# A change to a kernel

A Trainium2 kernel in raw Bass. Each change is traced through the code before it is run; then its result is given, and at the end why.

## The inputs

From the reference program:

~~~python
kernel_name = 'mk_xattn_seq_d2_seqx_r4_06a0a1'
~~~

The reference program's inputs, by name, type and shape:

~~~text
x: float32 [8, 100, 512]
ctx_2048: float32 [8, 361, 512]
mask_BxS2_bf1: bool [8, 361]
L0_xattn_ln1_scale: float32 [512]
L0_xattn_ln1_offset: float32 [512]
L0_xattn_wq1: float32 [512, 2048]
L0_xattn_bq1: float32 [2048]
L0_xattn_wk1: float32 [512, 2048]
L0_xattn_bk1: float32 [2048]
L0_xattn_wv1: float32 [512, 2048]
L0_xattn_bv1: float32 [2048]
L0_xattn_wo1: float32 [2048, 512]
L0_xattn_bo1: float32 [512]
L0_xattn_bias_k1: float32 [1, 1, 16, 128]
L0_xattn_bias_v1: float32 [1, 1, 16, 128]
L0_xattn_ln2_scale: float32 [512]
L0_xattn_ln2_offset: float32 [512]
L0_xattn_wq2: float32 [512, 2048]
L0_xattn_bq2: float32 [2048]
L0_xattn_wk2: float32 [512, 2048]
L0_xattn_bk2: float32 [2048]
L0_xattn_wv2: float32 [512, 2048]
L0_xattn_bv2: float32 [2048]
L0_xattn_wo2: float32 [2048, 512]
L0_xattn_bo2: float32 [512]
L0_xattn_bias_k2: float32 [1, 1, 16, 128]
L0_xattn_bias_v2: float32 [1, 1, 16, 128]
L0_xattn_ln_mlp_scale: float32 [512]
L0_xattn_ln_mlp_offset: float32 [512]
L0_xattn_w_fc1: float32 [512, 2048]
L0_xattn_b_fc1: float32 [2048]
L0_xattn_w_fc2: float32 [2048, 512]
L0_xattn_b_fc2: float32 [512]
L1_xattn_ln1_w: float32 [512]
L1_xattn_ln1_b: float32 [512]
L1_xattn_q_w: float32 [512, 512]
L1_xattn_q_b: float32 [512]
L1_xattn_k_w: float32 [512, 512]
L1_xattn_k_b: float32 [512]
L1_xattn_v_w: float32 [512, 512]
L1_xattn_v_b: float32 [512]
L1_xattn_cproj_w: float32 [512, 512]
L1_xattn_cproj_b: float32 [512]
L1_xattn_ln2_w: float32 [512]
L1_xattn_ln2_b: float32 [512]
L1_xattn_fc_w: float32 [512, 2048]
L1_xattn_fc_b: float32 [2048]
L1_xattn_proj_w: float32 [2048, 512]
L1_xattn_proj_b: float32 [512]
~~~

## The kernel

This version passes the check below. Parts that the changes do not touch are left out, as marked.

~~~python
import itertools
from contextlib import ExitStack
import concourse.bass as bass
from concourse import mybir
ALU = mybir.AluOpType
ACT = mybir.ActivationFunctionType
F32 = mybir.dt.float32
F32R = mybir.dt.float32r
U8 = mybir.dt.uint8
P = 128
BATCH, LQ, LK, D = 8, 100, 361, 512
NB = BATCH // 2
ROWS = NB * LQ
LT = LK + 1
DC = D // P
TC = 3
TK = [P, P, LT - 2 * P]
PW = TC * P
HEADS = 16
HG = 4
HD1 = 32
FF = 16
# ... lines 23 to 26 left out
GN = 16
NU = GN * 16
NTAIL = 11
LAG = 3
PB = 3
STAGE = 3
MS = 4
MB = 3
NF = 2 * FF
NS = 2 * 16
NU1 = NS * HG
NAT, TRA = TC * D, DC * LT
CTXW = 3072
HALF_T = TRA // 2
# ... lines 41 to 54 left out
def stage_of(G):
    return (G // HG) % 2, (G // HG) // 2
def tails(n):
    G, u = divmod(n, 16)
# ... lines 59 to 66 left out
        elif u in (5, 6):
# ... lines 68 to 86 left out
def mlp_norm_at(m, F, u):
    return MLP_NORM[m].get(F - u)
T_MLP = [270, 350]
T_ATT1 = 304
def job_list():
# ... lines 92 to 100 stand in the diff
                add(16 * G + 11 + h // 2, "q", G + 1, h)
                add(16 * G + 13 + h, "k", G + 1, h)
            if G + 1 < GN:
                add(16 * G + 14 + h, "v", G, h)
# ... lines 105 to 113 left out
    for f in range(1, NF):
        if f + 2 <= NF - 1:
            add(T_MLP[0] + f - 1, "a", f + 2)
# ... lines 117 to 127 stand in the diff
        add(T_MLP[1] + f - 1, "b", F + f)
    return [(due, key) for due, _, key in sorted(jobs)]
JOBS = job_list()
JOB = {key: j for j, (_, key) in enumerate(JOBS)}
IN_W1 = {("a", 1): 0, ("b", 0): 1, ("a", 2): 2, **{("1c", 1, j): j for j in range(4)}}
# ... lines 133 to 140 stand in the diff
    G, k = divmod(un, 16)
    return 16 * G + (7 + k if k < 12 else 19)
def natural_load_step(un):
# ... lines 144 to 151 left out
for i_ in range(2, 4 * GN):
# ... lines 153 to 158 stand in the diff
    col = column_table()
    norms = [("L0_xattn_ln1_scale", "L0_xattn_ln1_offset"), ("L0_xattn_ln2_scale", "L0_xattn_ln2_offset"),
             ("L0_xattn_ln_mlp_scale", "L0_xattn_ln_mlp_offset"), ("L1_xattn_ln1_w", "L1_xattn_ln1_b"),
             ("L1_xattn_ln2_w", "L1_xattn_ln2_b")]
# ... lines 163 to 169 stand in the diff
        def sb(name, shape, dt, at=None, skip=0):
# ... lines 171 to 183 left out
        qT = sb("qT", [P, 2, HG * ROWS], F32R)
        hT0 = sb("hT", [P, 2, DC * ROWS], F32R)
        xT = sb("xT", [P, 2, DC * ROWS], F32)
        kring = sb("kring", [P, HG, 2, D], F32R)
        mring = sb("mring", [P, MS, 2, D], F32R)
        stage = sb("stage", [P, STAGE, D], F32)
        ctxT = sb("ctxT", [P, 2, 2, TRA], F32R)
# ... lines 191 to 202 left out
        stat = sb("stat", [P, 16], F32)
        nmax, denom, rden, eps = stat[:, 0:4], stat[:, 4:8], stat[:, 8:12], stat[:, 12:13]
        ctxT_raw = sb("ctxT_raw", [P, 2, 2, TRA], F32, place["ctxT"])
        ctxN_raw = sb("ctxN_raw", [P, DC, 2, PW], F32, place["ctxN"])
        hT1 = sb("hT1", [P, 2, DC * ROWS], F32R, place["qT"])
        HT = [hT0, hT1]
# ... lines 209 to 219 left out
        q3 = sb("q3", [3 * HD1, 2, HG, 4 * LQ], F32R, place["U"])
        k3 = sb("k3", [3 * HD1, 2, HG, LT], F32R, place["U"], 12800)
        v1 = sb("v1", [P, 2, 2, TC * D], F32R, place["U"], 25600)
# ... lines 223 to 229 stand in the diff
        V_BANK = [5, 6, 7, 5]
        O_LAST = [5, 6, 7, 4]
        ACC = [2, 3, 4, 7]
# ... lines 233 to 237 left out
        def sem(name):
            return ctx.enter_context(nc.semaphore(name))
        S.cols_in = sem("cols_in")
        S.ident_cleared = sem("ident_cleared")
        S.ident_ready = sem("ident_ready")
        S.mean_ready = sem("mean_ready")
        S.prob_cleared = sem("prob_cleared")
        S.extra_a = sem("extra_a")
        S.extra_ready = sem("extra_ready")
        S.eps_ready = sem("eps_ready")
        S.w_hi = sem("w_hi")
        S.wb_hi = sem("wb_hi")
        S.w_ready = sem("w_ready")
        S.q_mm = sem("q_mm")
        S.k_mm = sem("k_mm")
        S.s_mm = sem("s_mm")
        S.t_mm = sem("t_mm")
        S.u_mm = sem("u_mm")
        S.v_mm = sem("v_mm")
        S.o_mm = sem("o_mm")
        S.q_hi = sem("q_hi")
        S.q_lo = sem("q_lo")
        S.k_hi = sem("k_hi")
        S.k_lo = sem("k_lo")
        S.k_col = sem("k_col")
        S.nm_ready = sem("nm_ready")
        S.exp_ready = sem("exp_ready")
        S.rden_ready = sem("rden_ready")
        S.p_ready = sem("p_ready")
        S.pt_hi = sem("pt_hi")
        S.pt_lo = sem("pt_lo")
        S.p0_copied = sem("p0_copied")
        S.u_hi = sem("u_hi")
        S.u_lo = sem("u_lo")
        S.v_tmp = sem("v_tmp")
        S.v_hi = sem("v_hi")
        S.v_lo = sem("v_lo")
        S.x_add = sem("x_add")
        S.ln_sum = sem("ln_sum")
        S.ln_mean = sem("ln_mean")
        S.ln_cent = sem("ln_cent")
        S.ln_sq = sem("ln_sq")
        S.ln_ss = sem("ln_ss")
        S.ln_var = sem("ln_var")
        S.ln_std = sem("ln_std")
        S.ln_rstd = sem("ln_rstd")
        S.ln_cs = sem("ln_cs")
        S.ln_y = sem("ln_y")
        S.ln_hi = sem("ln_hi")
        S.ln_lo = sem("ln_lo")
        S.up_mm = sem("up_mm")
        S.dn_mm = sem("dn_mm")
        S.m_mm = sem("m_mm")
        S.m_gelu = sem("m_gelu")
        S.m_hi = sem("m_hi")
        S.m_lo = sem("m_lo")
        S.m_add = sem("m_add")
        S.q1_mm = sem("q1_mm")
        S.q1_hi = sem("q1_hi")
        S.q1_lo = sem("q1_lo")
        S.p1_cleared = sem("p1_cleared")
        S.mask_a = sem("mask_a")
        S.mask_ready = sem("mask_ready")
        S.k1_mm = sem("k1_mm")
        S.k1_hi = sem("k1_hi")
        S.k1_lo = sem("k1_lo")
        S.v1_mm = sem("v1_mm")
        S.v1_hi = sem("v1_hi")
        S.v1_lo = sem("v1_lo")
        S.s1_mm = sem("s1_mm")
        S.nm1_ready = sem("nm1_ready")
        S.exp1_ready = sem("exp1_ready")
        S.rden1_ready = sem("rden1_ready")
        S.p1_ready = sem("p1_ready")
        S.p1_act = sem("p1_act")
        S.t1_mm = sem("t1_mm")
        S.pt1_hi = sem("pt1_hi")
        S.pt1_lo = sem("pt1_lo")
        S.a_mm = sem("a_mm")
# ... lines 317 to 323 stand in the diff
        S.k1w_hi = sem("k1w_hi")
        S.k1w_lo = sem("k1w_lo")
        S.v1w_in = sem("v1w_in")
        S.v1w_hi = sem("v1w_hi")
        S.v1w_lo = sem("v1w_lo")
        S.c_mm = sem("c_mm")
        S.c_add = sem("c_add")
        S.cT_hi = sem("cT_hi")
# ... lines 332 to 340 stand in the diff
        S.qs_out = [sem(f"qs_out{k}") for k in range(2)]
        S.qm_in = [sem(f"qm_in{k}") for k in range(2)]
        S.out_saved = [sem(f"out_saved{k}") for k in range(2)]
        def f32(ap):
            return ap.bitcast(F32)
        def two(t):
            return [t[:, p_] for p_ in range(2)]
        def place_of(key):
            if key in IN_W1:
                return two(w1[:, IN_W1[key]])
            if key[0] == "k":
                return two(kring[:, key[2]])
            return two(mring[:, M_AT[key] % MS])
        def w_cols(key, c):
            return [w[:, c * P:(c + 1) * P] for w in place_of(key)]
        def released(key):
            kind = key[0]
            if kind == "q":
                return S.q_mm, HG * key[1] + key[2] + 1
            if kind == "v":
                return S.v_mm, HG * key[1] + key[2] + 1
            if kind == "o":
                return S.o_mm, DC * key[1] + DC
            if kind == "a":
                return S.up_mm, key[1] + 1
            if kind == "b":
                return S.dn_mm, key[1] + 1
            if kind == "1q":
                return S.q1_mm, 4 + key[1] + 1
            return S.c_mm, DC
# ... lines 371 to 377 left out
        def hT_c(hT, p_, c):
            return hT[:, p_, c * ROWS:(c + 1) * ROWS]
# ... lines 380 to 393 left out
        def head_col(name, G, h):
            layer = stage_of(G)[1]
            k = col[f"L0_xattn_{name}{layer + 1}"] + HG * (G % HG) + h
            return cols[:, k:k + 1]
        def col_c(name, c):
# ... lines 399 to 410 stand in the diff
            if li < 6:
# ... lines 412 to 414 left out
            return S.c_add, DC * (li - 7)
# ... lines 416 to 422 stand in the diff
            if Q < 4:
                return Q % 2, 32 * (Q // 2)
# ... lines 425 to 430 stand in the diff
        S_CPROJ = NS // 2 + BEHIND + 1
# ... lines 432 to 454 left out
        def _(sp):
            loaded = [0]
            def load_jobs(upto):
                for j in range(loaded[0], min(upto, len(JOBS))):
                    if j >= STAGE:
# ... lines 460 to 474 stand in the diff
                if un >= DC:
                    sp.wait_ge(S.u_mm, un - DC + 1)
                sp.dma_start(ctxN_raw[:, c, 1, :], T["ctx"][stage_of(G)[0] * NB + b, :, c * PW:(c + 1) * PW])\
# ... lines 478 to 485 left out
            def save_q(Q):
                half, j = divmod(Q, 4)
# ... lines 488 to 506 left out
            def load_k(s):
# ... lines 508 to 510 left out
                else:
                    sp.wait_ge(S.o_mm, DC * GN)
# ... lines 513 to 535 stand in the diff
                sp.wait_ge(S.up_mm, 3)
                sp.wait_ge(S.dn_mm, 1)
                for j in range(4):
                    sp.dma_start(w1_raw[:, j, 1, :], T["1v"][j]).then_inc(S.v1w_in, 16)
            def load_keys_weight():
                sp.wait_ge(S.k_mm, NU)
                for j in range(4):
                    sp.dma_start(kring_raw[:, j, 1, :], T["1k"][j]).then_inc(S.k1w_in, 16)
            def load_mask(b):
                if b < 2:
                    sp.wait_ge(S.v_tmp, HG * GN)
                else:
                    sp.wait_ge(S.mask_ready, b - 1)
                sp.dma_start(mask_u8[0:LQ, b % 2, 0:LK], T["mask"][b:b + 1, :].broadcast_to([LQ, LK]))\
                    .then_inc(S.mask_in[b % 2], 16)
# ... lines 551 to 557 stand in the diff
            load_jobs(STAGE)
            load_jobs(STAGE + 2)
            load_ctxT(1)
            load_jobs(len([key for due, key in JOBS if due < 0]))
            for c in range(DC):
                load_ctxN(c)
# ... lines 564 to 569 stand in the diff
                    if un >= DC:
                        load_ctxN(un)
                if n % 4 == 3 and 0 <= n // 4 - 1 < 4 * GN:
# ... lines 573 to 593 left out
            load_q(1)
# ... lines 595 to 602 stand in the diff
                    load_ctxT(4 * GN + s // 4 + 2)
                if s % 4 == 2 and s // 4 + 2 < BATCH:
                    load_mask(s // 4 + 2)
                if s - 1 - S_Q1 in range(4):
# ... lines 607 to 616 stand in the diff
                    save_out(0, F - FF)
            load_jobs(len(JOBS))
# ... lines 619 to 623 left out
        def _(pool):
# ... lines 625 to 628 left out
            def place_free(key):
                kind = key[0]
# ... lines 631 to 637 left out
                elif M_AT[key] >= MS:
                    pool.wait_ge(*released(IN_M[M_AT[key] - MS]))
            def split(j):
                key = JOBS[j][1]
                src = stage[:, j % STAGE, :]
# ... lines 643 to 649 stand in the diff
                    pool.wait_ge(S.w_hi, POOL_HIGH[j])
                nc.gpsimd.tensor_tensor(lo, src, f32(hi), ALU.subtract).then_inc(S.w_ready, 1)
            def convert_mask(b):
                if b < 2:
                    pool.wait_ge(S.v_lo, HG * GN)
# ... lines 655 to 658 left out
                nc.gpsimd.tensor_scalar(mask, mask_u8[0:LQ, b % 2, 0:LK], 1.0, 1.0, ALU.mult, ALU.mult)\
# ... lines 660 to 675 stand in the diff
                if lnb_free(li):
                    pool.wait_ge(*lnb_free(li))
                dst = lnb[:, 0, :]
                nc.gpsimd.tensor_tensor(dst, x_c(half, 0), x_c(half, 1), ALU.add).then_inc(S.ln_sum, 1)
                for c in (2, 3):
                    pool.wait_ge(S.ln_sum, 3 * li + c - 4)
                    nc.gpsimd.tensor_tensor(dst, dst, x_c(half, c), ALU.add).then_inc(S.ln_sum, 1)
            def norm_square_sum(li):
# ... lines 684 to 687 left out
                for c in (2, 3):
                    pool.wait_ge(S.ln_sq, DC * li + c + 1)
                    pool.wait_ge(S.ln_ss, 3 * li + c - 4)
                    nc.gpsimd.tensor_tensor(dst, dst, ln_q[k][:, c, :], ALU.add).then_inc(S.ln_ss, 1)
            def norm_scale(li):
                k = norm_buffer(li)
                pool.wait_ge(S.ln_rstd, 2 * li + 2)
                for c in range(DC):
                    y = ln_c[k][:, c, :]
# ... lines 697 to 703 stand in the diff
            extra += [(s7 + 0.3, 0, norm_sum, 7), (s7 + 2.9, 0, norm_square_sum, 7), (s7 + 6.6, 0, norm_scale, 7),
                      (s8 + 0.95, 0, norm_sum, 8),
                      (s8 + 4.6, 0, norm_square_sum, 8), (s8 + 8.6, 0, norm_scale, 8)]
# ... lines 707 to 714 left out
        def _(pe):
            def split_mms(dst, parts_l, parts_r, first, last):
                order = [(0, 0), (0, 1), (1, 0)]
                for k, (a, b) in enumerate(order):
                    mm = pe.matmul(dst, parts_l[a], parts_r[b], start=first and k == 0,
                                   stop=last and k == len(order) - 1)
                return mm
            def tile_ready(key):
                pe.wait_ge(S.w_ready, JOB[key] + 1)
            def norm_ready(li):
# ... lines 725 to 732 stand in the diff
                for c in range(DC):
                    pe.wait_ge(S.ln_sq, c + 1)
                    mm = pe.matmul(bank[T_BANK][:, 0:ROWS], mean_w[:], ln_q[0][:, c, :], start=c == 0, stop=c == DC - 1)
                mm.then_inc(S.ln_var, 1)
            def norm_mean(li):
                pe.wait_ge(S.ln_sum, 3 * li)
                if li <= 4:
                    pe.wait_ge(S.q_lo, HG * HG * li)
# ... lines 741 to 748 left out
            def queries(G, h):
# ... lines 750 to 765 stand in the diff
                G, b, h = n // 16, n % 16 // HG, n % HG
                i = n // HG
                key = ("k", G, h)
                if b == 0:
                    tile_ready(key)
                if n >= 2:
                    pe.wait_ge(S.k_lo, n - 1)
                for c in range(DC):
                    if h == 0 and c % 2 == 0:
                        pe.wait_ge(S.cT_hi, 2 * i + c // 2 + 1)
                        pe.wait_ge(S.cT_lo, 2 * i + c // 2 + 1)
                    mm = split_mms(bank[n % 2][:, 0:LT], w_cols(key, c), ctxT_c(i, c), c == 0, c == DC - 1)
                mm.then_inc(S.k_mm, 1)
# ... lines 779 to 791 left out
            def turn(n):
# ... lines 793 to 795 left out
                for t in range(TC):
                    mm = pe.transpose(bank[T_BANK][:, t * LQ:(t + 1) * LQ], prob[0:LQ, n % PB, t * P:(t + 1) * P],
                                      ident[0:LQ, 0:LQ])
                mm.then_inc(S.t_mm, 1)
            def value_sums(G, k):
                un = 16 * G + k
# ... lines 802 to 805 left out
                pe.wait_ge(S.cN_hi, un + 1)
# ... lines 807 to 812 stand in the diff
                    K = TK[t]
                    mm = split_mms(bank[U_BANK[c % 2]][:, 0:ROWS],
                                   [ctxN[0:K, c, p_, t * P:(t + 1) * P] for p_ in range(2)],
                                   [pT[0:K, b % 2, p_, t * ROWS:(t + 1) * ROWS] for p_ in range(2)],
                                   t == 0, t == TC - 1)
                mm.then_inc(S.u_mm, 1)
            def values(G, h):
# ... lines 820 to 830 left out
                for c in range(DC):
                    mm = split_mms(bank[V_BANK[h]][:, 0:ROWS], w_cols(key, c), [u_head(p_, c, h) for p_ in range(2)],
                                   c == 0, c == DC - 1)
                mm.then_inc(S.v_mm, 1)
            def project(G, c):
                for h in range(HG):
# ... lines 837 to 849 left out
                    mm = split_mms(o_bank(G, c)[:, 0:ROWS], w_cols(key, c), [v_out(p_, h) for p_ in range(2)],
                                   h == 0, h == HG - 1)
                mm.then_inc(S.o_mm, 1)
            def up(f):
# ... lines 854 to 861 left out
                elif f == 2:
                    pe.wait_ge(S.x_add, DC * GN - 2)
                elif f == NF + 2:
                    pe.wait_ge(S.v1_lo, BATCH * TC)
                else:
                    pe.wait_ge(S.m_gelu, f - MB + 1)
# ... lines 868 to 874 stand in the diff
                mm.then_inc(S.up_mm, 1)
            def down(f):
# ... lines 877 to 880 left out
                if f == 0:
                    pe.wait_ge(S.nm_ready, NU)
# ... lines 883 to 888 left out
                for c in range(DC):
                    mm = split_mms(bank[ACC[c]][:, 0:ROWS], w_cols(key, c), gelu_parts(f),
# ... lines 891 to 894 left out
            def queries1(Q):
                half, j = divmod(Q, 4)
# ... lines 897 to 904 left out
                for c in range(DC):
                    mm = split_mms(q1_bank(Q), w_cols(key, c), [hT_c(hT0, 0, c), hT_c(hT0, 1, c)], c == 0, c == DC - 1)
                mm.then_inc(S.q1_mm, 1)
            def values1(b, t, chunks):
                i = 4 * GN + b
                if chunks[0] == 0:
# ... lines 911 to 914 left out
                    elif b == 0:
# ... lines 916 to 923 stand in the diff
                if c == DC - 1:
                    mm.then_inc(S.v1_mm, 1)
            def keys1(s, chunks):
                b, j = divmod(s, 4)
                i = 4 * GN + b
                if chunks[0] == 0:
                    if b == 0:
# ... lines 931 to 938 stand in the diff
                        pe.wait_ge(S.k1_lo, s)
                for c in chunks:
                    w = [kring[:, j, p_, c * P:(c + 1) * P] for p_ in range(2)]
                    mm = split_mms(bank[K1_BANK][:, 0:LT], w, ctxT_c(i, c), c == 0, c == DC - 1)
                if c == DC - 1:
                    mm.then_inc(S.k1_mm, 1)
# ... lines 945 to 968 left out
            def value_sums1(s, t):
# ... lines 970 to 978 left out
                mm = split_mms(bank[A1_BANK][:, 0:ROWS],
# ... lines 980 to 984 left out
            def project1(half, c):
                if c == 0:
                    for j in range(4):
                        tile_ready(("1c", half, j))
                    pe.wait_ge(S.at_in, (half + 1) * 16 * 64)
                    if half == 0:
                        pe.wait_ge(S.q1_lo, 8)
                    else:
                        pe.wait_ge(S.y_lo, NS)
                else:
# ... lines 995 to 1011 stand in the diff
                if LAG <= n < NU + LAG:
                    turn(n - LAG)
                if n == NU + 4:
# ... lines 1015 to 1084 left out
        def _(act):
            def high(dst, src, bias=0.0):
                return nc.scalar.activation(dst, src, ACT.Identity, bias=bias)
# ... lines 1088 to 1092 left out
            def norm_scale(li, chunks=range(DC)):
                k = norm_buffer(li)
                for c in chunks:
                    act.wait_ge(S.ln_sq, DC * li + c + 1)
                    nc.scalar.activation(ln_c[k][:, c, :], ln_c[k][:, c, :], ACT.Identity,
                                         scale=col_c(norm_cols(li)[0], c)).then_inc(S.ln_cs, 1)
# ... lines 1099 to 1102 left out
            def norm_high(li, chunks=range(DC)):
                k = norm_buffer(li)
                for c in chunks:
                    act.wait_ge(S.ln_y, DC * li + c + 1)
# ... lines 1107 to 1116 stand in the diff
                r, h = divmod(n, HG)
                act.wait_ge(S.t_mm, n + 1)
                high(p_rows(pT[:, r % 2, 0, :], h), turned(bank[T_BANK])).then_inc(S.pt_hi, 1)
                if h == 0 and r >= 2:
                    act.wait_ge(S.p0_in[(r - 2) % NB], 16 * ((r - 2) // NB + 1))
                high(p0_row[0:1, r % 2, h * LQ:(h + 1) * LQ], bank[T_BANK][0:1, 0:LQ]).then_inc(S.p0_copied, 1)
# ... lines 1123 to 1135 left out
            def gelu_high(f):
                bias, _, gelu = mlp[f // NF]
                act.wait_ge(S.up_mm, f + 1)
                if f == 0:
                    act.wait_ge(S.u_mm, NU)
                elif f == NF:
                    act.wait_ge(S.a_mm, NS - 4)
# ... lines 1143 to 1146 left out
                nc.scalar.activation(g, up_bank(f), gelu, bias=col_c(bias, f % FF))\
# ... lines 1148 to 1158 stand in the diff
                if Q == 0:
                    act.wait_ge(S.ln_lo, DC * 7)
# ... lines 1161 to 1185 left out
                nc.scalar.activation(x, x, ACT.Identity, scale=rden[0:LQ, k:k + 1]).then_inc(S.p1_act, 1)
# ... lines 1187 to 1193 stand in the diff
            def value_weight_high(j):
                act.wait_ge(S.v1w_in, 64)
                high(w1[:, j, 0, :], w1_raw[:, j, 1, :]).then_inc(S.v1w_hi, 1)
            def key_weight_high(j):
                act.wait_ge(S.k1w_in, 64)
                high(kring[:, j, 0, :], kring_raw[:, j, 1, :]).then_inc(S.k1w_hi, 1)
            def context_high(i, halves=(0, 1)):
                act.wait_ge(S.ctxT_in[i % 2], 16 * (i // 2 + 1))
                for k in halves:
                    a = slice(k * HALF_T, (k + 1) * HALF_T)
                    high(ctxT[:, i % 2, 0, a], ctxT_raw[:, i % 2, 1, a]).then_inc(S.cT_hi, 1)
            def natural_high(un):
                c = un % DC
# ... lines 1207 to 1220 stand in the diff
                if 1 <= n <= NU:
                    exponent(n - 1)
                if n == NU + 4:
# ... lines 1224 to 1247 left out
                if norm_at(n, VAR_STEP):
                    norm_scale(norm_at(n, VAR_STEP))
                if norm_at(n, 10):
# ... lines 1251 to 1256 stand in the diff
                        key1_high(0)
# ... lines 1258 to 1276 stand in the diff
                query1_high(Q)
# ... lines 1278 to 1323 left out
        def _(dve):
            def low(dst, src, bias, hi):
                return nc.vector.scalar_tensor_tensor(out=dst, in0=src, scalar=bias, in1=f32(hi),
                                                      op0=ALU.add, op1=ALU.subtract)
# ... lines 1328 to 1352 left out
            def norm_square_sum(li):
# ... lines 1354 to 1356 left out
                nc.vector.tensor_tensor(dst, ln_q[k][:, 0, :], ln_q[k][:, 1, :], ALU.add).then_inc(S.ln_ss, 1)
                for c in (2, 3):
                    dve.wait_ge(S.ln_sq, DC * li + c + 1)
                    dve.wait_ge(S.ln_ss, 3 * li + c - 4)
                    nc.vector.tensor_tensor(dst, dst, ln_q[k][:, c, :], ALU.add).then_inc(S.ln_ss, 1)
            def norm_rstd(li, parts=(0, 1)):
                dve.wait_ge(S.ln_std, li + 1)
# ... lines 1364 to 1373 stand in the diff
            def norm_low(li, chunks=range(DC)):
                k = norm_buffer(li)
                for c in chunks:
                    dve.wait_ge(S.ln_hi, DC * li + c + 1)
                    low(hT_c(HT[k], 1, c), ln_c[k][:, c, :], col_c(norm_cols(li)[1], c), hT_c(HT[k], 0, c))\
                        .then_inc(S.ln_lo, 1)
# ... lines 1380 to 1386 stand in the diff
                dve.wait_ge(S.k_hi, n + 1)
                nc.vector.tensor_scalar(kT[:, n % 2, :, 0], f32(extra_k[:, layer, HG * (G % HG) + h, :]), 1.0, None,
                                        ALU.mult).then_inc(S.k_col, 1)
                low(kT[:, n % 2, 1, 1:LT], bank[n % 2][:, 1:LT], head_col("bk", G, h), kT[:, n % 2, 0, 1:LT])\
                    .then_inc(S.k_lo, 1)
# ... lines 1392 to 1501 left out
            def context_low(i, k):
                a = slice(k * HALF_T, (k + 1) * HALF_T)
                dve.wait_ge(S.cT_hi, 2 * i + k + 1)
                rest(ctxT[:, i % 2, 1, a], ctxT_raw[:, i % 2, 1, a], ctxT[:, i % 2, 0, a]).then_inc(S.cT_lo, 1)
            def natural_low(un):
                c = un % DC
                dve.wait_ge(S.cN_hi, un + 1)
                rest(ctxN[:, c, 1, :], ctxN_raw[:, c, 1, :], ctxN[:, c, 0, :]).then_inc(S.cN_lo, 1)
# ... lines 1510 to 1523 stand in the diff
                nc.vector.tensor_copy(extra_k[:, layer, :, 0], cols[:, bk:bk + HEADS]).then_inc(S.extra_a, 1)
                dve.wait_ge(S.extra_a, 1 + layer)
                nc.vector.tensor_tensor(extra_k[:, layer, :, 1], cols[:, bk:bk + HEADS],
# ... lines 1527 to 1539 stand in the diff
                if 1 <= n <= NU:
                    normalise(n - 1)
                if n == NU + 4:
# ... lines 1543 to 1587 left out
            def mlp_steps(m):
                for F in range(NF):
# ... lines 1590 to 1605 left out
                    if mlp_norm_at(m, F, 3):
                        norm_centre(mlp_norm_at(m, F, 3))
                    if mlp_norm_at(m, F, 4):
# ... lines 1609 to 1621 stand in the diff
                query1_low(Q)
# ... lines 1623 to 1707 left out
~~~

## The check

Each version is built for the chip and then run in the instruction-level simulator with its race detector on. The run must end, and the outputs must be finite and agree with the reference within bounds. A version can fail by a data race, a semaphore race, a deadlock, NaN or inf, wrong values, a read of memory that it has not written, or a refusal by the build. The simulator fills memory that was never written with NaN and refuses most reads of bytes that still belong to an earlier tile. The race detector takes semaphore waits and drains, with what follows from them, as order. Queue order serves between TensorE's matmuls and transposes, except in the row-tile case below; on another engine it does not order a compute instruction's write after an earlier compute instruction's read, whatever the distance. It also counts as data races, when nothing orders them, two engines on one PSUM bank and 32-partition quadrant, reads included; two matmuls from different row tiles of one tiling mode into one bank and quadrant; and two Pool instructions in which different Q7 cores both read or both write the same 16 partitions, the cores being counted from each operand's start partition. A wait on an engine's compute instruction covers its earlier compute instructions. Most reads of SBUF or PSUM bytes last written under another tensor's name are refused, padding included.

## Change 1, to the kernel above

~~~diff
--- before.py
+++ after.py
@@ -92,9 +92,8 @@
     jobs = []
     def add(due, *key):
         jobs.append((due, len(jobs), key))
-    for h in range(HG):
-        add(-1, "k", 0, h)
-        add(-1, "q", 0, h)
+    for kind, h in (("k", 0), ("k", 1), ("q", 0), ("k", 2), ("k", 3), ("q", 1), ("q", 2), ("q", 3)):
+        add(-1, kind, 0, h)
     for G in range(GN):
         for h in range(HG):
             if G + 1 < GN:
@@ -117,11 +116,11 @@
         add(T_MLP[0] + f - 1, "b", f)
     for j in range(4):
         add(T_MLP[0] + NF - 2 + j // 2, "1q", j)
-        add(T_ATT1 + 14, "1c", 0, j)
-        add(T_ATT1 + 30, "1c", 1, j)
+        add(T_ATT1 + 12 + j, "1c", 0, j)
+        add(T_ATT1 + 29 + j // 2, "1c", 1, j)
     F = NF
-    for t in (("a", F), ("a", F + 1), ("b", F), ("a", F + 2)):
-        add(T_ATT1 + 20, *t)
+    for k, t in enumerate((("a", F), ("a", F + 1), ("b", F), ("a", F + 2))):
+        add(T_ATT1 + 20 + k, *t)
     for f in range(1, NF):
         if f + 2 < NF:
             add(T_MLP[1] + f - 1, "a", F + f + 2)
@@ -133,8 +132,9 @@
 IN_M = [key for _, key in JOBS if key not in IN_W1 and key[0] != "k"]
 M_AT = {key: i for i, key in enumerate(IN_M)}
 def by_scalar(key):
-    return key[0] == "b" and key[1] % NF > 0
+    return key[0] == "b" and key[1] % NF > 0 or key[0] == "a" and key[1] % NF > 2
 POOL_HIGH = list(itertools.accumulate(not by_scalar(key) for _, key in JOBS))
+SCALAR_HIGH = list(itertools.accumulate(by_scalar(key) for _, key in JOBS))
 def jobs_due(step):
     return sum(due <= step for due, _ in JOBS)
 def sum_step(un):
@@ -153,6 +153,7 @@
     for k_ in range(2):
         CONTEXT_HIGH.setdefault(4 * (i_ - 1) + [1 + k_, 1, 1, 1][(i_ - 1) % 4], []).append((i_, k_))
         CONTEXT_LOW.setdefault(4 * (i_ - 1) + [3, 3, 1 + k_, 1 + k_][(i_ - 1) % 4], []).append((i_, k_))
+SAVED = [4, 5, 6, 7, 20, 21, 22, 23]
 BY_POOL = [1, 2, 3, 4, 7, 8]
 MASK_DUE = [296, 297] + [T_ATT1 + 4 * (b - 1) + 1 for b in range(2, BATCH)]
 def build(nc, T, out):
@@ -163,7 +164,7 @@
     mlp = [("L0_xattn_b_fc1", "L0_xattn_b_fc2", ACT.Gelu),
            ("L1_xattn_fc_b", "L1_xattn_proj_b", ACT.Gelu_apprx_tanh)]
     k_dram = nc.dram_tensor("k_parts", [NS, P, 2, LT], F32, kind="Internal").ap()
-    y_dram = nc.dram_tensor("y_parts", [NS, P, 2, ROWS], F32, kind="Internal").ap()
+    c_dram = nc.dram_tensor("c_parts", [BATCH, P, 2, TRA], F32, kind="Internal").ap()
     q_dram = nc.dram_tensor("q_parts", [BATCH, P, 2, 4, LQ], F32, kind="Internal").ap()
     with ExitStack() as ctx:
         place = {"next": 16512}
@@ -223,7 +224,7 @@
         prob1 = sb("prob1", [P, PB, PW], F32, place["prob"])
         mask_off = sb("mask_off", [P, 2, LT], F32, place["prob"], 4608)
         qs = [sb("qs0", [P, 2, ROWS], F32R, place["lnb"]), sb("qs1", [P, 2, ROWS], F32R, place["prob"], 7520)]
-        attnT, heads_out = qT, qs[1]
+        attnT, heads_out = [qT, hT0], qs[1]
         bank = [ctx.enter_context(nc.psum_tensor(f"bank{i}", [P, 512], F32)) for i in range(8)]
         M_BANK, T_BANK = 5, 4
         U_BANK = [6, 7]
@@ -317,7 +318,6 @@
         S.y_hi = sem("y_hi")
         S.y_lo = sem("y_lo")
         S.at_in = sem("at_in")
-        S.y_out = sem("y_out")
         S.k1_out = [sem(f"k1_out{k}") for k in range(2)]
         S.k3_in = [sem(f"k3_in{k}") for k in range(2)]
         S.k1w_in = sem("k1w_in")
@@ -332,9 +332,12 @@
         S.cT_lo = sem("cT_lo")
         S.cN_hi = sem("cN_hi")
         S.cN_lo = sem("cN_lo")
+        S.x0_in = [sem(f"x0_in{k}") for k in range(2)]
+        S.table_a = sem("table_a")
         S.x_in = [sem(f"x_in{k}") for k in range(2)]
         S.w_in = [sem(f"w_in{k}") for k in range(STAGE)]
         S.ctxT_in = [sem(f"ctxT_in{k}") for k in range(2)]
+        S.ctx_saved = sem("ctx_saved")
         S.ctxN_in = [sem(f"ctxN_in{k}") for k in range(DC)]
         S.p0_in = [sem(f"p0_in{b}") for b in range(NB)]
         S.mask_in = [sem(f"mask_in{k}") for k in range(2)]
@@ -399,12 +402,14 @@
             return cols[:, col[name] + c:col[name] + c + 1]
         def ctxT_c(i, c, t0=0, t1=LT):
             return [ctxT[:, i % 2, p_, c * LT + t0:c * LT + t1] for p_ in range(2)]
+        def parts_in(i):
+            return S.ctxT_in[i % 2], 16 * 2 * GN + 32 * ((i - 4 * GN) // 2 + 1)
         def norm_half(li):
             return li % 2
         def norm_cols(li):
             return norms[li // 2]
         def norm_buffer(li):
-            return 1 if li in (5, 9) else 0
+            return 1 if li in (5, 8) else 0
         def x_complete(li):
             if li < 2:
                 return S.x_in[li], 16
@@ -416,7 +421,7 @@
         def hT_free(li):
             if li <= 4:
                 return S.q_mm, 16 * li
-            return {5: (S.s_mm, NU), 6: (S.up_mm, FF), 7: (S.q1_mm, 4), 8: (S.q1_mm, 8), 9: (S.c_mm, 2 * DC)}[li]
+            return {5: (S.s_mm, NU), 6: (S.up_mm, FF), 7: (S.q1_mm, 4), 8: (S.c_mm, DC), 9: (S.c_mm, 2 * DC)}[li]
         def lnb_free(li):
             return {7: (S.qs_out[0], 64), 8: (S.qs_out[0], 192)}.get(li)
         def qs_of(Q):
@@ -425,6 +430,8 @@
             return 0, 64 + 32 * (Q - 4)
         def o_bank(G, c):
             return bank[O_LAST[c] if G == GN - 1 else M_BANK]
+        def q_bank(G, h):
+            return bank[(V_BANK[h] if G == 0 else M_BANK)][:, 0:ROWS]
         KEYS1 = [[0, 1], [2, 3], [], []]
         VALUES1 = [[], [], [0, 1], [2, 3]]
         AHEAD, BEHIND = 3, 2
@@ -460,15 +467,27 @@
                         sp.wait_ge(S.w_ready, j - STAGE + 1)
                     sp.dma_start(stage[:, j % STAGE, :], source_of(JOBS[j][1])).then_inc(S.w_in[j % STAGE], 16)
                     loaded[0] = j + 1
+            def save_ctxT(i, p_):
+                sp.wait_ge(S.cT_lo, 2 * i + 2)
+                batch = stage_of(i // NB)[0] * NB + i % NB
+                sp.dma_start(c_dram[batch, :, p_], f32(ctxT[:, i % 2, p_, :])).then_inc(S.ctx_saved, 16)
             def load_ctxT(i):
                 if i >= 2:
                     before = i - 2
                     if before < 4 * GN:
                         sp.wait_ge(S.k_mm, HG * before + HG)
+                        if before in SAVED:
+                            sp.wait_ge(S.ctx_saved, 32 * (SAVED.index(before) + 1))
                     else:
                         sp.wait_ge(S.k1_mm, 4 * (before - 4 * GN) + 4)
                         sp.wait_ge(S.v1_mm, TC * (before - 4 * GN) + TC)
-                batch = stage_of(i // NB)[0] * NB + i % NB if i < 4 * GN else i - 4 * GN
+                if i >= 4 * GN:
+                    sp.wait_ge(S.ctx_saved, 32 * BATCH)
+                    for p_ in range(2):
+                        sp.dma_start(f32(ctxT[:, i % 2, p_, :]), c_dram[i - 4 * GN, :, p_])\
+                            .then_inc(S.ctxT_in[i % 2], 16)
+                    return
+                batch = stage_of(i // NB)[0] * NB + i % NB
                 sp.dma_start(ctxT_raw[:, i % 2, 1, :], T["ctx"][batch, :, NAT:NAT + TRA]).then_inc(S.ctxT_in[i % 2], 16)
             def load_ctxN(un):
                 G, b, c = un // 16, un % 16 // DC, un % DC
@@ -513,23 +532,14 @@
                 for k, _, k_part in PARTS3:
                     sp.dma_start(f32(k3[k * HD1:(k + 1) * HD1, s % 2]),
                                  k_dram[s, :, k_part].rearrange("(i r) n -> r i n", i=HG)).then_inc(S.k3_in[s % 2], 16)
-            def save_heads(t):
-                sp.wait_ge(S.y_lo, t + 1)
-                sp.dma_start(y_dram[t], f32(heads_out[:])).then_inc(S.y_out, 16)
-            def load_heads(t):
-                b, j = divmod(t, 4)
-                sp.wait_ge(S.y_out, 16 * (t + 1))
-                if b >= NB:
-                    sp.wait_ge(S.c_mm, DC)
-                for i in range(HG):
-                    r, a = slice(i * HD1, (i + 1) * HD1), j * ROWS + b % NB * LQ
-                    sp.dma_start(f32(attnT[r, :, a:a + LQ]), y_dram[t, r, :, i * LQ:(i + 1) * LQ]).then_inc(S.at_in, 16)
             def move_heads(t):
                 b, j = divmod(t, 4)
                 sp.wait_ge(S.y_lo, t + 1)
+                if b >= NB:
+                    sp.wait_ge(S.q1_mm, 8)
                 for i in range(HG):
                     r, a = slice(i * HD1, (i + 1) * HD1), j * ROWS + b % NB * LQ
-                    sp.dma_start(f32(attnT[r, :, a:a + LQ]), f32(heads_out[r, :, i * LQ:(i + 1) * LQ]))\
+                    sp.dma_start(f32(attnT[b // NB][r, :, a:a + LQ]), f32(heads_out[r, :, i * LQ:(i + 1) * LQ]))\
                         .then_inc(S.at_in, 16)
             def load_values_weight():
                 sp.wait_ge(S.v_tmp, HG * GN)
@@ -551,7 +561,9 @@
             def save_out(half, c):
                 sp.wait_ge(S.m_add, DC * (2 + half) + c + 1)
                 sp.dma_start(out[half, :, c * ROWS:(c + 1) * ROWS], x_c(half, c)).then_inc(S.out_saved[half], 16)
-            sp.dma_start(xT[:, 0], T["x"][0]).then_inc(S.x_in[0], 16)
+            for k in range(2):
+                a = slice(2 * k * ROWS, (2 * k + 2) * ROWS)
+                sp.dma_start(xT[:, 0, a], T["x"][0, :, a]).then_inc(S.x0_in[k], 16)
             load_jobs(1)
             load_ctxT(0)
             sp.dma_start(cols[:], T["cols"]).then_inc(S.cols_in, 16)
@@ -564,6 +576,8 @@
             sp.dma_start(xT[:, 1], T["x"][1]).then_inc(S.x_in[1], 16)
             for n in range(NU + NTAIL):
                 load_jobs(jobs_due(n - 1) + STAGE)
+                if n % 4 in (1, 2) and n // 4 in SAVED:
+                    save_ctxT(n // 4, n % 4 - 1)
                 if n % 4 == 0 and n // 4 + 1 in range(2, 4 * GN):
                     load_ctxT(n // 4 + 1)
                 for un in NATURAL.get(n, ()):
@@ -595,8 +609,6 @@
             for s in range(NS + BEHIND):
                 if s + 1 < NS:
                     load_k(s + 1)
-                if s >= BEHIND + 1:
-                    save_heads(s - BEHIND - 1)
                 if s + AHEAD - 1 < NS:
                     save_k(s + AHEAD - 1)
                 if s % 4 == 1 and s // 4 + 2 < BATCH:
@@ -607,10 +619,9 @@
                     save_q(4 + s - 1 - S_Q1)
                 if s % 4 == 3 and s // 4 + 1 in range(2, BATCH):
                     load_q(s // 4 + 1)
-                if s >= BEHIND + 1:
-                    load_heads(s - BEHIND - 1)
                 load_jobs(jobs_due(T_ATT1 + s - 1) + STAGE)
-            move_heads(NS - 1)
+                if s >= BEHIND:
+                    move_heads(s - BEHIND)
             for F in range(NF):
                 load_jobs(jobs_due(T_MLP[1] + F - 1) + STAGE)
                 if F - FF in range(DC):
@@ -643,7 +654,7 @@
                 hi, lo = place_of(key)
                 pool.wait_ge(S.w_in[j % STAGE], 16 * (j // STAGE + 1))
                 if by_scalar(key):
-                    pool.wait_ge(S.wb_hi, key[1] - key[1] // NF)
+                    pool.wait_ge(S.wb_hi, SCALAR_HIGH[j])
                 else:
                     place_free(key)
                     nc.gpsimd.tensor_scalar(hi, src, 1.0, 1.0, ALU.mult, ALU.mult).then_inc(S.w_hi, 1)
@@ -660,16 +671,6 @@
                     .then_inc(S.mask_a, 1)
                 pool.wait_ge(S.mask_a, b + 1)
                 nc.gpsimd.tensor_scalar(mask, mask, -1.0, FMAX, ALU.add, ALU.mult).then_inc(S.mask_ready, 1)
-            def split_context(i):
-                pool.wait_ge(S.ctxT_in[i % 2], 16 * (i // 2 + 1))
-                for k in range(2):
-                    a = slice(k * HALF_T, (k + 1) * HALF_T)
-                    src, hi = ctxT_raw[:, i % 2, 1, a], ctxT[:, i % 2, 0, a]
-                    nc.gpsimd.tensor_scalar(hi, src, 1.0, 1.0, ALU.mult, ALU.mult).then_inc(S.cT_hi, 1)
-                    pool.wait_ge(S.cT_hi, 2 * i + k + 1)
-                    nc.gpsimd.tensor_tensor(ctxT[:, i % 2, 1, a], src, f32(hi), ALU.subtract).then_inc(S.cT_lo, 1)
-            def second_context(b):
-                split_context(4 * GN + b)
             def norm_sum(li):
                 half = norm_half(li)
                 pool.wait_ge(*x_complete(li))
@@ -697,7 +698,6 @@
                     pool.wait_ge(S.ln_cs, DC * BY_POOL.index(li) + c + 1)
                     nc.gpsimd.tensor_tensor(y, y, lnb[:, 1, :], ALU.mult).then_inc(S.ln_y, 1)
             extra = [(due, 3, convert_mask, b) for b, due in enumerate(MASK_DUE)]
-            extra += [(T_ATT1 + 4 * (b - 2) + 2.2, 2, second_context, b) for b in range(2, BATCH)]
             for n0, li in LN_GROUP.items():
                 extra += [(n0 - 6.5, 0, norm_sum, li), (n0 + 3.6, 0, norm_square_sum, li), (n0 + 9.4, 0, norm_scale, li)]
             s7, s8 = T_ATT1, T_ATT1 + S_CPROJ
@@ -725,8 +725,8 @@
                 pe.wait_ge(S.ln_hi, DC * li + DC)
                 pe.wait_ge(S.ln_lo, DC * li + DC)
             def first_mean():
-                pe.wait_ge(S.x_in[0], 16)
                 for c in range(DC):
+                    pe.wait_ge(S.x0_in[c // 2], 16)
                     mm = pe.matmul(bank[M_BANK][:, 0:ROWS], mean_w[:], x_c(0, c), start=c == 0, stop=c == DC - 1)
                 mm.then_inc(S.ln_mean, 1)
             def first_var():
@@ -750,16 +750,21 @@
                 key = ("q", G, h)
                 tile_ready(key)
                 if h == 0:
-                    if G % HG == 0:
+                    if G % HG == 0 and G:
                         norm_ready(G // HG)
                     if G >= 2:
                         pe.wait_ge(S.x_add, DC * (G - 2) + DC)
                     elif G == 1:
                         pe.wait_ge(S.q_lo, HG)
-                else:
+                elif G:
                     pe.wait_ge(S.q_lo, HG * G + h)
+                elif h == 3:
+                    pe.wait_ge(S.q_lo, 1)
                 for c in range(DC):
-                    mm = split_mms(bank[M_BANK][:, 0:ROWS], w_cols(key, c), [hT_c(hT0, 0, c), hT_c(hT0, 1, c)],
+                    if G == 0 and h == 0:
+                        pe.wait_ge(S.ln_hi, c + 1)
+                        pe.wait_ge(S.ln_lo, c + 1)
+                    mm = split_mms(q_bank(G, h), w_cols(key, c), [hT_c(hT0, 0, c), hT_c(hT0, 1, c)],
                                    c == 0, c == DC - 1)
                 mm.then_inc(S.q_mm, 1)
             def keys(n):
@@ -807,6 +812,8 @@
                 pe.wait_ge(S.cN_lo, un + 1)
                 if un >= 2:
                     pe.wait_ge(S.u_lo, un - 1)
+                else:
+                    pe.wait_ge(S.q_lo, un + 2)
                 if G >= 1 and k < 2:
                     pe.wait_ge(S.v_tmp, HG * (G - 1) + 2 + k)
                 for t in range(TC):
@@ -868,7 +875,7 @@
                 li = {0: 4, FF: 5, 2 * FF: 8, 3 * FF: 9}
                 if f in li:
                     norm_ready(li[f])
-                hT = HT[f // FF % 2]
+                hT = HT[norm_buffer([4, 5, 8, 9][f // FF])]
                 for c in range(DC):
                     mm = split_mms(up_bank(f), w_cols(key, c), [hT_c(hT, 0, c), hT_c(hT, 1, c)],
                                    c == 0, c == DC - 1)
@@ -916,8 +923,7 @@
                         pe.wait_ge(S.q1_lo, {1: 4, 2: 3}[t])
                     else:
                         pe.wait_ge(S.v1_lo, TC * b + t)
-                    pe.wait_ge(S.cT_hi, 2 * i + 2)
-                    pe.wait_ge(S.cT_lo, 2 * i + 2)
+                    pe.wait_ge(*parts_in(i))
                 for c in chunks:
                     mm = split_mms(v1_bank(b, t)[0:TK[t], :], ctxT_c(i, c, t * P, t * P + TK[t]),
                                    two(w1[:, c]), c == 0, c == DC - 1)
@@ -931,8 +937,7 @@
                         pe.wait_ge(S.k1w_hi, j + 1)
                         pe.wait_ge(S.k1w_lo, j + 1)
                     if j == 0:
-                        pe.wait_ge(S.cT_hi, 2 * i + 2)
-                        pe.wait_ge(S.cT_lo, 2 * i + 2)
+                        pe.wait_ge(*parts_in(i))
                     if s == 0:
                         pe.wait_ge(S.m_gelu, NF - 1)
                     else:
@@ -995,17 +1000,17 @@
                     pe.wait_ge(S.c_add, DC * half + c)
                 for j in range(4):
                     mm = split_mms(bank[CPROJ_BANK[half]][:, 0:ROWS], w_cols(("1c", half, j), c),
-                                   [attnT[:, p_, j * ROWS:(j + 1) * ROWS] for p_ in range(2)], j == 0, j == 3)
+                                   [attnT[half][:, p_, j * ROWS:(j + 1) * ROWS] for p_ in range(2)], j == 0, j == 3)
                 mm.then_inc(S.c_mm, 1)
             pe.wait_ge(S.mean_ready, 1)
             first_mean()
             first_var()
-            keys(0)
-            keys(1)
+            for n in range(4):
+                keys(n)
             queries(0, 0)
             pe.wait_ge(S.ident_ready, 1)
             for n in range(NU + NTAIL):
-                if 2 <= n < NU:
+                if 4 <= n < NU:
                     keys(n)
                 if 1 <= n <= NU:
                     logits(n - 1)
@@ -1107,10 +1112,12 @@
                     high(hT_c(HT[k], 0, c), ln_c[k][:, c, :], col_c(norm_cols(li)[1], c)).then_inc(S.ln_hi, 1)
             def query_high(G, h):
                 act.wait_ge(S.q_mm, HG * G + h + 1)
-                high(qT[:, 0, h * ROWS:(h + 1) * ROWS], bank[M_BANK][:, 0:ROWS], head_col("bq", G, h))\
+                high(qT[:, 0, h * ROWS:(h + 1) * ROWS], q_bank(G, h), head_col("bq", G, h))\
                     .then_inc(S.q_hi, 1)
             def key_high(n):
                 act.wait_ge(S.k_mm, n + 1)
+                if n in (2, 3):
+                    act.wait_ge(S.s_mm, n - 1)
                 high(kT[:, n % 2, 0, 1:LT], bank[n % 2][:, 1:LT], head_col("bk", n // 16, n % HG))\
                     .then_inc(S.k_hi, 1)
             def turned_high(n):
@@ -1148,11 +1155,11 @@
                     .then_inc(S.m_gelu, 1)
                 act.wait_ge(S.m_gelu, f + 1)
                 high(gelu_parts(f)[0], g).then_inc(S.m_hi, 1)
-            def second_high(f):
-                j = JOB[("b", f)]
+            def tile_high(key):
+                j = JOB[key]
                 act.wait_ge(S.w_in[j % STAGE], 16 * (j // STAGE + 1))
-                act.wait_ge(*released(IN_M[M_AT[("b", f)] - MS]))
-                high(place_of(("b", f))[0], stage[:, j % STAGE, :]).then_inc(S.wb_hi, 1)
+                act.wait_ge(*released(IN_M[M_AT[key] - MS]))
+                high(place_of(key)[0], stage[:, j % STAGE, :]).then_inc(S.wb_hi, 1)
             def query1_high(Q):
                 half, j = divmod(Q, 4)
                 act.wait_ge(S.q1_mm, Q + 1)
@@ -1187,7 +1194,7 @@
             def value_sum1_high(s):
                 act.wait_ge(S.a_mm, s + 1)
                 if s:
-                    act.wait_ge(S.y_out, 16 * s)
+                    act.wait_ge(S.at_in, 64 * s)
                 else:
                     act.wait_ge(S.qs_out[1], 64)
                 high(heads_out[:, 0, :], bank[A1_BANK][:, 0:ROWS], col_c("L1_xattn_v_b", s % 4)).then_inc(S.y_hi, 1)
@@ -1207,14 +1214,19 @@
                 act.wait_ge(S.ctxN_in[c], 16 * (un // DC + 1))
                 high(ctxN[:, c, 0, :], ctxN_raw[:, c, 1, :]).then_inc(S.cN_hi, 1)
             act.wait_ge(S.eps_ready, 1)
+            nc.scalar.activation(stat[:, 13:14], eps, ACT.Square).then_inc(S.table_a, 1)
+            context_high(0)
             norm_square(0)
-            context_high(0)
+            nc.scalar.activation(stat[:, 14:15], eps, ACT.Sqrt).then_inc(S.table_a, 1)
             norm_std(0)
             act.wait_ge(S.cols_in, 16)
-            norm_high(0)
+            key_high(0)
+            norm_high(0, (0,))
+            key_high(1)
+            norm_high(0, (1, 2, 3))
             query_high(0, 0)
             for n in range(NU + NTAIL):
-                if n < NU:
+                if 2 <= n < NU:
                     key_high(n)
                 if LAG <= n < NU + LAG:
                     turned_high(n - LAG)
@@ -1251,6 +1263,8 @@
                     norm_high(norm_at(n, 10))
             def mlp_steps(m):
                 for F in range(NF):
+                    if F + 3 < NF:
+                        tile_high(("a", NF * m + F + 3))
                     if F + 2 < NF:
                         gelu_high(NF * m + F + 2)
                     elif m == 0 and F == NF - 2:
@@ -1258,19 +1272,19 @@
                     elif m == 0:
                         query1_high(0)
                     if F + 1 < NF:
-                        second_high(NF * m + F + 1)
+                        tile_high(("b", NF * m + F + 1))
                     if m == 0 and F in range(13, 17):
                         value_weight_high(F - 13)
                     if m == 0 and F in range(25, 29):
                         key_weight_high(F - 25)
-                    if m == 0 and F in (10, 11):
-                        context_high(4 * GN + F - 10)
                     if mlp_norm_at(m, F, 3):
                         norm_square(mlp_norm_at(m, F, 3))
                     if mlp_norm_at(m, F, 6):
                         norm_std(mlp_norm_at(m, F, 6))
                     if mlp_norm_at(m, F, 7):
-                        norm_high(mlp_norm_at(m, F, 7))
+                        norm_high(mlp_norm_at(m, F, 7), (0, 1) if m == 0 else range(DC))
+                    if m == 0 and mlp_norm_at(m, F, 8):
+                        norm_high(mlp_norm_at(m, F, 8), (2, 3))
             mlp_steps(0)
             key1_high(1)
             for Q in (1, 2, 3):
@@ -1364,10 +1378,10 @@
                 for k in parts:
                     a = slice(k * ROWS // 2, (k + 1) * ROWS // 2)
                     nc.vector.reciprocal(lnb[:, 1, a], lnb[:, 0, a]).then_inc(S.ln_rstd, 1)
-            def norm_scale(li):
+            def norm_scale(li, chunks=range(DC)):
                 k = norm_buffer(li)
                 dve.wait_ge(S.ln_rstd, 2 * li + 2)
-                for c in range(DC):
+                for c in chunks:
                     y = ln_c[k][:, c, :]
                     nc.vector.scalar_tensor_tensor(out=y, in0=y, scalar=col_c(norm_cols(li)[0], c),
                                                    in1=lnb[:, 1, :], op0=ALU.mult, op1=ALU.mult).then_inc(S.ln_y, 1)
@@ -1380,7 +1394,7 @@
             def query_low(G, h):
                 dve.wait_ge(S.q_hi, HG * G + h + 1)
                 a = slice(h * ROWS, (h + 1) * ROWS)
-                low(qT[:, 1, a], bank[M_BANK][:, 0:ROWS], head_col("bq", G, h), qT[:, 0, a]).then_inc(S.q_lo, 1)
+                low(qT[:, 1, a], q_bank(G, h), head_col("bq", G, h), qT[:, 0, a]).then_inc(S.q_lo, 1)
             def key_low(n):
                 G, h = n // 16, n % HG
                 layer = stage_of(G)[1]
@@ -1510,14 +1524,10 @@
             nc.vector.memset(mean_w[:], 1.0 / D).then_inc(S.mean_ready, 1)
             nc.vector.memset(eps, EPS).then_inc(S.eps_ready, 1)
             nc.vector.memset(prob[:], 0.0).then_inc(S.prob_cleared, 1)
-            dve.wait_ge(S.x_in[0], 16)
             norm_centre(0)
             context_low(0, 0)
             context_low(0, 1)
-            norm_rstd(0)
             dve.wait_ge(S.cols_in, 16)
-            norm_scale(0)
-            norm_low(0)
             for layer in range(2):
                 bk = col[f"L0_xattn_bias_k{layer + 1}"]
                 bias_v, bv = col[f"L0_xattn_bias_v{layer + 1}"], col[f"L0_xattn_bv{layer + 1}"]
@@ -1527,13 +1537,22 @@
                                         f32(extra_k[:, layer, :, 0]), ALU.subtract).then_inc(S.extra_ready, 1)
                 nc.vector.tensor_tensor(extra_v[:, layer, :], cols[:, bias_v:bias_v + HEADS],
                                         cols[:, bv:bv + HEADS], ALU.subtract).then_inc(S.extra_ready, 1)
+            norm_rstd(0)
             dve.wait_ge(S.extra_ready, 4)
             dve.wait_ge(S.prob_cleared, 1)
+            key_low(0)
+            norm_scale(0, (0, 1))
+            norm_low(0, (0,))
+            key_low(1)
+            norm_scale(0, (2,))
+            norm_low(0, (1,))
+            norm_scale(0, (3,))
+            norm_low(0, (2, 3))
             query_low(0, 0)
             for n in range(NU + NTAIL):
                 if 1 <= n <= NU:
                     maximum(n - 1)
-                if n < NU:
+                if 2 <= n < NU:
                     key_low(n)
                 if LAG <= n < NU + LAG:
                     turned_low(n - LAG)
@@ -1609,13 +1628,20 @@
                         norm_square_sum(mlp_norm_at(m, F, 4))
                     if mlp_norm_at(m, F, 6):
                         norm_rstd(mlp_norm_at(m, F, 6))
-                    if mlp_norm_at(m, F, 7):
-                        norm_scale(mlp_norm_at(m, F, 7))
-                    if mlp_norm_at(m, F, 8):
-                        norm_low(mlp_norm_at(m, F, 8))
-                    if m == 0 and F in (12, 13):
-                        context_low(4 * GN + F - 12, 0)
-                        context_low(4 * GN + F - 12, 1)
+                    if m == 0:
+                        if mlp_norm_at(m, F, 7):
+                            norm_scale(mlp_norm_at(m, F, 7), (0, 1))
+                        if mlp_norm_at(m, F, 8):
+                            norm_scale(mlp_norm_at(m, F, 8), (2, 3))
+                        if mlp_norm_at(m, F, 9):
+                            norm_low(mlp_norm_at(m, F, 9), (0, 1))
+                        if mlp_norm_at(m, F, 10):
+                            norm_low(mlp_norm_at(m, F, 10), (2, 3))
+                    else:
+                        if mlp_norm_at(m, F, 7):
+                            norm_scale(mlp_norm_at(m, F, 7))
+                        if mlp_norm_at(m, F, 8):
+                            norm_low(mlp_norm_at(m, F, 8))
             mlp_steps(0)
             key1_low(1)
             for Q in (1, 2, 3):
~~~

### Trace

1. Hunks in order.
- `job_list`: the first jobs become k0, k1, q0, k2, k3, q1, q2, q3; the dues of `1c` and of the second MLP's first tiles are spread out.
- `by_scalar` covers `a` tiles with `f % NF > 2`; `SCALAR_HIGH` counts `wb_hi`.
- `SAVED`; `c_dram` replaces `y_dram`; `attnT` becomes `[qT, hT0]`; `y_out` goes; `x0_in`, `table_a`, `ctx_saved` come.
- `parts_in`; `norm_buffer` 1 for li 5, 8; `hT_free(8)` is `c_mm >= 4`; `q_bank` uses banks 5, 6, 7, 5 for G = 0.
- SP: `save_ctxT`, reload from `c_dram`, `move_heads` for every t, `x` half 0 in two DMAs.
- Pool: `wb_hi` wait; `split_context` removed.
- TensorE: `first_mean`, `queries`, `value_sums`, `up`, `values1`, `keys1`, `project1`; the prologue runs `keys(0..3)` before `queries(0, 0)`.
- ScalarE: `key_high(2)`, `key_high(3)` wait on `s_mm`; `tile_high`; `at_in` wait; two `stat` activations; prologue holds `key_high(0)`, `key_high(1)`.
- VectorE: prologue holds `key_low(0)`, `key_low(1)`; the `x_in[0]` wait goes; norm steps are chunked.

2. TensorE order at the start: `first_mean`, `first_var`, `keys(0)`, `keys(1)`, `keys(2)`, `keys(3)`, `queries(0, 0)`, then the loop, where `logits(0)` stands at n = 1 and `logits(1)` at n = 2. `keys` waits `if n >= 2: pe.wait_ge(S.k_lo, n - 1)`. So `keys(2)` needs `k_lo >= 1` (bank 0 freed) and `keys(3)` needs `k_lo >= 2` (bank 1 freed).

3. Can `k_lo` reach 2 before `queries(0, 0)`? VectorE: `key_low(0)` waits `k_hi >= 1`, `norm_scale(0, (0, 1))`, `norm_low(0, (0,))` waits `ln_hi >= 1`, `key_low(1)` waits `k_hi >= 2`. ScalarE: `key_high(0)` waits `k_mm >= 1`, `norm_high(0, (0,))` waits `ln_y >= 1`, `key_high(1)` waits `k_mm >= 2`. `ln_y` reaches 1 in `norm_scale(0, (0, 1))`, behind `key_low(0)` and ahead of `key_low(1)`. None of these needs a query, so `k_lo` reaches 2 and `keys(3)` runs.

4. `queries(0, 0)` waits `ln_hi` and `ln_lo >= c + 1`. ScalarE `norm_high(0, (1, 2, 3))` waits `ln_y` 2, 3, 4. VectorE: `norm_scale(0, (2,))` gives 3, `norm_low(0, (1,))` waits `ln_hi >= 2`, `norm_scale(0, (3,))` gives 4, `norm_low(0, (2, 3))` waits `ln_hi` 3, 4. Each is met in turn. Tiles: jobs 0 to 4 are k0, k1, q0, k2, k3; SP loads five jobs (`STAGE + 2`) before `load_ctxT(1)`; k tiles sit in `kring[:, h]`, and q0 is `M_AT` 0.

5. Do the new `s_mm` waits close a cycle? ScalarE loop: n = 0 has no `key_high`; n = 1 runs `exponent(0)`; n = 2 runs `key_high(2)`, waiting `s_mm >= 1`; n = 3 waits `s_mm >= 2`. `kT[:, 0]` holds head 0 until `logits(0)` completes, so the wait is the right one. `logits(0)` needs keys of head 0 and `query_low(0, 0)`, all in the prologues. `logits(1)` at n = 2 needs query (0, 1), issued from lines left out. No cycle shows in the printed lines.

6. VectorE `key_low(2)` writes `kT[:, 0, :, 0]` and the low part after `k_hi >= 3`, which follows `s_mm >= 1`: ordered behind `logits(0)`. `keys(4)` writes bank 0 after `k_lo >= 3`, and TensorE has issued `logits(2)` at n = 3 before it; `key_high(4)` waits `k_mm >= 5`, which covers that earlier matmul. Closed by the `k_mm` wait.

7. Banks of the G = 0 queries: 5, 6, 7, 5. `queries(0, 0)` overwrites bank 5 after `ln_lo >= 1`, a VectorE instruction later than `norm_centre(0)`, the reader of the mean. h = 3 waits `q_lo >= 1` before reusing bank 5. Banks 6 and 7 are `U_BANK`: `value_sums` un = 0 waits `q_lo >= 2`, un = 1 waits `q_lo >= 3`, which cover heads 1 and 2. `norm_mean(1)` waits `q_lo >= 16`; `queries(1, 0)` waits `q_lo >= 4`. Whether `logits` uses banks 6 or 7 is in lines left out.

8. `x` loading. `first_mean` waits `x0_in[c // 2] >= 16` per chunk, one semaphore per DMA. VectorE loses its `x_in[0]` wait; `norm_centre(0)` reads the mean, which follows both waits, but its own lines are left out. `x_complete(0)` still returns `x_in[0]`, now never incremented. The printed caller is Pool's `norm_sum`, for li in `BY_POOL` = 1, 2, 3, 4, 7, 8; li = 0 is absent. `norm_centre` could call it, yet the removed separate wait before it suggests otherwise; the lines are left out.

9. `ctx_saved`. SP at n = 16: `load_ctxT(5)`; n = 17, 18: `save_ctxT(4, 0)`, `save_ctxT(4, 1)` after `cT_lo >= 10`; n = 20: `load_ctxT(6)` waits `ctx_saved >= 32`. The next save is at n = 21, behind that wait, so only context 4's two DMAs can supply 32. The same holds for 64, 96, 128 (n = 32), 160 (n = 88), up to 256 at `load_ctxT(25)`. Batches: i = 4..7 give G = 1, half 0, batches 0..3; i = 20..23 give G = 5, half 1, batches 4..7. All eight rows of `c_dram` are written before the wait for 256.

10. Reload counts. Each slot takes 32 single loads: 512 = `16 * 2 * GN`. i = 64, 65 wait 544; i = 66, 67 wait 576; i = 71 waits 640. Load 66 waits `k1_mm >= 4` and `v1_mm >= 3`, which follow the wait for 544, so increments do not mix. Load 64 waits `k_mm >= 252`. The reload writes under the name `ctxT`, which `ctxT_c` reads.

11. `wb_hi`. ScalarE increments a3, b1, a4, b2, and so on. Jobs: a(f+2) and b(f) are due at `T_MLP + f - 1`, with a added first: a3, b1, a4, b2, the same order, ending a31, b29, b30, b31. `tile_high` waits for the tile four places back in `IN_M`: for a5 that is a3, released at `up_mm >= 4`, needing Pool's split of a3 and `m_gelu >= 1`, both earlier. For a35 it is a33 or earlier: `IN_M` runs a32, a33, b32, a34, 1c0-free 1q/1c0 entries before them, so a35 waits on a32, `up_mm >= 33`. TensorE's order of `up` and `down` is left out.

12. `move_heads`. Move t waits `y_lo >= t + 1`; `value_sum1_high(t + 1)` waits `at_in >= 64 (t + 1)` before writing `heads_out`, so move t + 1 issues only after all four DMAs of move t landed. Half 1 writes `hT0` after `q1_mm >= 8`, its last readers; that must arrive by s = 18, and `S_Q1` is left out. `project1` waits 1024 and 2048. The DMA writes `hT0` under its own name, 1600 columns as in `qT`.

13. Norm buffers. li = 8 writes `hT1` (over `qT`) after `c_mm >= 4`, when `project1(0)` has finished reading `qT`; li = 9 writes `hT0` after `c_mm >= 8`. `up` reads buffers 0, 1, 1, 0 to match. Buffer 1's `ln_c` and `ln_q` now serve li = 8 during attention; their placement is left out.

14. `stat[:, 13:14]` and `stat[:, 14:15]` are written from `eps` after `eps_ready >= 1`, in columns outside `nmax`, `denom`, `rden`, `eps`. DRAM growth only; three net new semaphores.

15. Weighing. No printed line gives a certain fault. Possible ones rest on omitted lines: the early `keys(2)`, `keys(3)` against unseen waits, buffer 1 for li = 8, and `x_complete(0)`. The riskiest new access is `key_high(2)` overwriting `kT[:, 0]`, closed by `act.wait_ge(S.s_mm, n - 1)`. The forecast is a pass, with moderate confidence.

Verdict before the run: it passes the check (chance of passing: 62 in 100).

### Result

The version passed the check. It also gave the right result on a Trainium2 chip.

## Why change 1 passed

A near version read memory that it had not written, or went out of bounds:

~~~text
RuntimeError: Attempt to read data for sbuf tensor ctxT_raw_71 (id: 28) accessed memory that's potentially conflicting with
  - ctxT_57 (line 182, 
~~~

From that version to this one:

~~~diff
--- before.py
+++ after.py
@@ -471,5 +471,5 @@
                 sp.wait_ge(S.cT_lo, 2 * i + 2)
                 batch = stage_of(i // NB)[0] * NB + i % NB
-                sp.dma_start(c_dram[batch, :, p_], ctxT_raw[:, i % 2, p_, :]).then_inc(S.ctx_saved, 16)
+                sp.dma_start(c_dram[batch, :, p_], f32(ctxT[:, i % 2, p_, :])).then_inc(S.ctx_saved, 16)
             def load_ctxT(i):
                 if i >= 2:
@@ -485,5 +485,5 @@
                     sp.wait_ge(S.ctx_saved, 32 * BATCH)
                     for p_ in range(2):
-                        sp.dma_start(ctxT_raw[:, i % 2, p_, :], c_dram[i - 4 * GN, :, p_])\
+                        sp.dma_start(f32(ctxT[:, i % 2, p_, :]), c_dram[i - 4 * GN, :, p_])\
                             .then_inc(S.ctxT_in[i % 2], 16)
                     return
~~~

The most fragile place is the new round trip of the split context through `c_dram`. The tensor `ctxT_raw` is allocated over the same bytes as `ctxT` (`place["ctxT"]`). The check refuses most reads of bytes last written under another tensor's name. That rule comes from the description of the check and the message.

Before a save, `context_high` has written part 0 as `ctxT[:, i % 2, 0, a]` and `context_low` has written part 1 as `ctxT[:, i % 2, 1, a]`. The save waits `sp.wait_ge(S.cT_lo, 2 * i + 2)`, which covers both parts, because `context_low` itself waits on `cT_hi`. It then reads `f32(ctxT[:, i % 2, p_, :])`, the name of the last writer.

The near version read `ctxT_raw[:, i % 2, p_, :]` there. Its message names a read of `ctxT_raw_71` conflicting with `ctxT_57`; the message does not name the instruction, but the line in `save_ctxT` is the only read of `ctxT_raw` in which the two versions differ.

The reload has the mirror risk: `ctxT_c` reads `ctxT`, so the DMA writes `f32(ctxT[...])`. A refusal at that matmul read in the near version is likely (not run). Both names address the same bytes, so the near version would likely be right on a chip (not run).

The trace in hindsight. Steps 9 and 10 decided it, in part. Step 10 checked the name on the reload; step 9 ordered `save_ctxT` but never checked the name it reads, where the near version failed. Step 15 named `key_high(2)` as the riskiest access instead.

Step 9 is false in one number: "160 (n = 88)". The wait for 160 belongs to `before` = 20, so to `load_ctxT(22)`, which stands at n = 84; at n = 88 `load_ctxT(23)` waits for 192. Step 14 is false in "DRAM growth only": `c_parts` has 8 x 2 x 1448 = 23168 elements for each of the 128 rows, fewer than the 32 x 2 x 400 = 25600 of `y_parts`, which it replaces.

Steps 5, 7, 8, 11, 12 and 13 rested on left-out lines. The pass settles them: no cycle, no wait on `x_in[0]`, no clash in buffer 1 for li = 8.

To carry over. When a change adds a DMA that saves or reloads a buffer with two aliased tensor names, check that each new read uses the name under which those bytes were last written, and that each new write uses the name its next reader uses.
